# A change to a kernel

A Trainium2 kernel in raw Bass. Each change is traced through the code before it is run; then its result is given, and at the end why.

## The inputs

From the reference program:

~~~python
kernel_name = 'mk_flamingo_gated_d1_seqx_r4_35d3f4'
~~~

The reference program's inputs, by name, type and shape:

~~~text
x: float32 [32, 128, 512]
ctx_2048: float32 [32, 128, 512]
g_xattn: float32 [1]
g_ffn: float32 [1]
L0_xattn_Wi: float32 [1536, 16]
L0_xattn_bi: float32 [16]
L0_xattn_Wf: float32 [1536, 16]
L0_xattn_bf: float32 [16]
L0_xattn_ln_scale: float32 [512]
L0_ffn_W_r: float32 [8, 512]
L0_ffn_b_r: float32 [8]
L0_ffn_W1: float32 [2048, 512]
L0_ffn_b1: float32 [2048]
L0_ffn_W2: float32 [512, 2048]
L0_ffn_b2: float32 [512]
L0_ffn_A1: float32 [8, 8, 512]
L0_ffn_B1: float32 [8, 2048, 8]
L0_ffn_A2: float32 [8, 8, 2048]
L0_ffn_B2: float32 [8, 512, 8]
~~~

## The kernel

This version passes the check below. Parts that the changes do not touch are left out, as marked.

~~~python
from contextlib import ExitStack
import concourse.bass as bass
from concourse import mybir
F32 = mybir.dt.float32
F16 = mybir.dt.float16
ALU = mybir.AluOpType
ACT = mybir.ActivationFunctionType
AX = mybir.AxisListType.X
P = 128
WS = 64.0
LORA = 2.0
EPS_LN = 1e-5
EPS = 1e-6
class Count:
    def __init__(self, sem, per):
        self.sem, self.per = sem, per
    def at(self, n, k):
        return n * self.per + k
def past(n):
    return not isinstance(n, int) or n >= 0
def apart(eng, n, passed):
    if not isinstance(n, int):
        eng.sem_inc(passed.sem)
def flamingo_kernel(nc, x, ctx_tok, ctx_T, gx, gf, wgate, bgate, lnscale, w1t, w2t, b1c, b2, a1r, br, b1lo, a2t, b2lo,
                    out):
    NB, S, D = x.shape
    NP = NB // 2
    DC = D // P
    NH = wgate.shape[2] // 2
    DH = D // NH
    FF = w1t.shape[1]
    FC = FF // P
    NS = FC // 2
    NE = br.shape[0]
    R64 = b1lo.shape[0]
    RK = R64 // NE
    T = 2 * S
    HB = 2 * NH
    NR = 8
    SC = float(DH) ** -0.5
    AC = R64 + NE
# ... lines 42 to 46 left out
    with ExitStack() as ctx:
        def sb(name, shape, dt=F32):
            return ctx.enter_context(nc.sbuf_tensor(name, shape, dt))
        def cnt(name, per):
            return Count(ctx.enter_context(nc.semaphore(name)), per)
        Y = [ctx.enter_context(nc.psum_tensor(f"y{b}", [P, D], F32)) for b in range(2)]
        U = ctx.enter_context(nc.psum_tensor("u_lora", [P, 512], F32))
        H = [ctx.enter_context(nc.psum_tensor(f"hid{b}", [P, 512], F32)) for b in range(2)]
        R = [ctx.enter_context(nc.psum_tensor(f"ring{b}", [P, 512], F32)) for b in range(2)]
        G = ctx.enter_context(nc.psum_tensor("gates_av", [P, 512], F32))
        w1 = [sb(f"w1_{i}", [P, DC, FF], F16) for i in "hl"]
        w2 = [sb(f"w2_{i}", [P, FC, D], F16) for i in "hl"]
        b1w = [sb(f"b1w_{i}", [P, FF], F16) for i in "hl"]
        a2 = sb("a2", [P, FC, 2, R64], F16)
        a1 = [sb(f"a1_{i}", [P, DC, AC], F16) for i in "hl"]
        b2w = [sb(f"b2w_{i}", [P, D], F16) for i in "hl"]
        wgs = [sb(f"wg_{i}", [P, 2 * DC, 2 * NH], F16) for i in "hl"]
        b1s = sb("b1s", [P, FC])
        bg = sb("bg", [P, 4 * NH])
        lnsg = sb("lnsg", [P, D])
        b2g = sb("b2g", [P, D])
        brb = sb("brb", [P, 2, NE])
        tg = sb("tg", [P, 4])
        ident = sb("ident", [P, P])
# ... lines 71 to 80 left out
        vin = sb("vin", [P, 2, D])
        vaug = [sb(f"vaug_{i}", [P, 2, NH, DH + 1], F16) for i in "hl"]
        qn = sb("qn", [P, 2, D])
        qT = [sb(f"qT_{i}", [P, DC, 2, P], F16) for i in "hl"]
        gb = sb("gb", [P, 4 * NH])
        gt = sb("gt", [P, 4, HB])
        aT = sb("aT", [HB, P])
        MT = sb("MT", [HB, P])
        FM = sb("FM", [HB, P])
        em = sb("em", [HB, P])
        emt = sb("emt", [P, HB])
        acol = sb("acol", [P, HB])
        decay = sb("decay", [P, 2, NH, P])
        Ct = sb("Ct", [P, 2, 4, P])
        Cs = [sb(f"C_{i}", [P, 4, 4, P], F16) for i in "hl"]
        u = sb("u", [P, HB, DH + 1])
        uc = sb("uc", [P, 2, D])
# ... lines 98 to 100 left out
        x1 = sb("x1", [P, 2, D])
# ... lines 102 to 110 left out
        ohs = sb("ohs", [P, 2, NE])
        c2 = sb("c2", [P, 2])
        u1s = sb("u1s", [P, 2 * NE, RK])
        zf = sb("zf", [P, 2, 2 * NE, RK])
        zsp = sb("zsp", [P, 4, 2, R64], F16)
        zs = sb("zs", [P, 2, T], F16)
        rb = sb("rb", [P, T])
        hid = sb("hid01", [P, 2, 2, 512])
        gv = [sb(f"gv_{i}", [P, 2, 2, 512], F16) for i in "hl"]
        uv = sb("uv", [P, 4, 2 * NE, RK])
        wg = uv[:, :, :, :].rearrange("p a b c -> p (a b c)")[:, 0:3 * DC * 2 * NH].rearrange("p (c h) -> p c h", h=2 * NH)
        z2sp = sb("z2sp", [P, 2, 2, R64], F16)
        z2s = sb("z2s", [P, 2, P], F16)
        xoo = sb("xoo", [P, 4, D])
        mscr = nc.dram_tensor("mscr", (HB, P), F32, kind="Internal").ap()
        stage = [hid[:, :, :, :].rearrange("p a b c -> p (a b c)"), xoo[:, :, :].rearrange("p a b -> p (a b)"),
                 sb("stage", [P, FF])[:, :]]
        SB = len(stage)
        ld_c = cnt("ld_c", 0)
        ld_x, ld_k, ld_v, ld_r = cnt("ld_x", 16), cnt("ld_k", 16), cnt("ld_v", 16), cnt("ld_r", 16)
        ld_w = [cnt(f"ld_w{i}", 0) for i in range(SB)]
        w_hi, w_lo = cnt("w_hi", 0), cnt("w_lo", 0)
        m_wr, st_o = cnt("m_wr", 16), cnt("st_o", 16)
        m_bc = [cnt(f"m_bc{b}", 16) for b in range(2)]
        passed = cnt("passed", 0)
        c_pool, c_dve, c_act = cnt("c_pool", 0), cnt("c_dve", 0), cnt("c_act", 0)
        cp_k, cp_v = cnt("cp_k", 2), cnt("cp_v", 2)
        ln1, rs1, q_nd = cnt("ln1", 3), cnt("rs1", 2), cnt("q_nd", 2)
        qt_p, qt_h, qt_l = cnt("qt_p", 2), cnt("qt_h", 2), cnt("qt_l", 2)
        gat_p, gat_s, gat_e, lf_d, lf_p = cnt("gat_p", 1), cnt("gat_s", 2), cnt("gat_e", 2), cnt("lf_d", 1), cnt("lf_p", 1)
        mx_d = cnt("mx_d", 4)
        em_a, em_p, em_s = cnt("em_a", 1), cnt("em_p", 1), cnt("em_s", 1)
        dec_a, dec_g = cnt("dec_a", 4), cnt("dec_g", 4)
        qk_p, c_d, c_hi, c_lo = cnt("qk_p", 8), cnt("c_d", 8), cnt("c_hi", 8), cnt("c_lo", 8)
        av_p, av_s = cnt("av_p", 4), cnt("av_s", 4)
        po_d = [cnt(f"po_d{b}", 9) for b in range(2)]
        po_a = [cnt(f"po_a{b}", 2) for b in range(2)]
        po_g = [cnt(f"po_g{b}", 1) for b in range(2)]
        ln2, rs2, xn_d = cnt("ln2", 3), cnt("rs2", 2), cnt("xn_d", 2)
        xt_p, xt_h, xt_l = cnt("xt_p", 2), cnt("xt_h", 2), cnt("xt_l", 2)
        ro_p, ro_d, ro_e, z_p, z_s = cnt("ro_p", 1), cnt("ro_d", 23), cnt("ro_e", 1), cnt("z_p", 2), cnt("z_s", 2)
        base_p, g0_a, del_p, g1_a = cnt("base_p", NS), cnt("g0_a", 2 * NS), cnt("del_p", NS), cnt("g1_a", 2 * NS)
        v_d_, g_d_, hi_a, lo_d = cnt("v_d", NS), cnt("g_d", NS), cnt("hi_a", 2 * NS), cnt("lo_d", 2 * NS)
        w2_p = cnt("w2_p", NS)
        z2_d, z2_p, z2_s, y_p, y_d = cnt("z2_d", 6), cnt("z2_p", 1), cnt("z2_s", 1), cnt("y_p", 1), cnt("y_d", 2)
        xo_d = cnt("xo_d", 3)
        block = ctx.enter_context(nc.Block())
        NCONST = 9
        jobs = []
        for c in range(DC):
            jobs.append(([(w1t[c * P:(c + 1) * P, :], 0, P, 0, FF)], [(0, FF, WS, [w[:, c, :] for w in w1])]))
        for c in range(4):
            n = FC // 4
            src = w2t[c * n * P:(c + 1) * n * P, :].rearrange("(k p) d -> p k d", p=P)
# ... lines 165 to 176 left out
        WSLOT = {(-2, 5): (0,), (-2, 6): (1,), (-1, 0): (2, 3), (-1, 1): (4,), (-1, 2): (5, 6), (-1, 5): (7,),
                 (-1, 6): (8,), (-1, 7): (9,)}
        def staged(j, c0, c1_, dst):
            v = stage[j % SB][:, c0:c1_]
            return v if len(dst[0].shape) == 2 else v.rearrange("p (k r) -> p k r", r=dst[0].shape[2])
        def bc2(ap):
            return ap.unsqueeze(1).to_broadcast([P, 2, ap.shape[1]])
        def unit(j):
            return decay[:, j // 2, 8 * (j % 2):8 * (j % 2) + 8, :]
        def steps(eng, body):
            body(-2)
            body(-1)
            body(0)
            with eng.Fori(1, NP - 2) as t:
                body(t)
            body(NP - 2)
            body(NP - 1)
            body(NP)
        def ok(n):
            return not isinstance(n, int) or 0 <= n < NP
        @block.sync
        def _(sp):
            def load_x(n):
                if past(n - 1):
                    sp.wait_ge(q_nd.sem, q_nd.at(n - 1, 2))
                sp.dma_start(xin[:, :, :], x_d[n]).then_inc(ld_x.sem, 16)
            def load(n):
                if past(n - 1):
                    sp.wait_ge(cp_k.sem, cp_k.at(n - 1, 2))
                sp.dma_start(kin[:, :, :], k_d[n]).then_inc(ld_k.sem, 16)
                if past(n - 1):
                    sp.wait_ge(cp_v.sem, cp_v.at(n - 1, 2))
                sp.dma_start(vin[:, :, :], v_d[n]).then_inc(ld_v.sem, 16)
            def weights(j):
                if j >= SB:
                    sp.wait_ge(w_hi.sem, sum(parts[:j - SB + 1]))
                    sp.wait_ge(w_lo.sem, sum(parts[:j - SB + 1]))
                for src, p0, p1, c0, c1_ in jobs[j][0]:
                    dst = stage[j % SB][p0:p1, c0:c1_]
                    if len(src.shape) == 3:
                        dst = dst.rearrange("p (a b) -> p a b", b=src.shape[2])
                    sp.dma_start(dst, src).then_inc(ld_w[j % SB].sem, 16)
            def spread_m(n):
                sp.wait_ge(mx_d.sem, mx_d.at(n, 3))
                if past(n - 1):
                    sp.wait_ge(m_bc[1].sem, m_bc[1].at(n - 1, 16))
                sp.dma_start(mscr, MT[:, :]).then_inc(m_wr.sem, 16)
                sp.wait_ge(m_wr.sem, m_wr.at(n, 16))
                for b in range(2):
                    if past(n - 1):
                        sp.wait_ge(c_d.sem, c_d.at(n - 1, 4 * b + 4))
                    sp.dma_start(decay[:, b, :, :].rearrange("p h s -> p (h s)"),
                                 mscr[b * NH:(b + 1) * NH, :].rearrange("h s -> (h s)").partition_broadcast(P))\
                        .then_inc(m_bc[b].sem, 16)
            def body(t):
                u_, m, p = t - 1, t + 1, t + 2
                if isinstance(t, int) and t == -2:
                    load_x(0)
                    load(0)
                    sp.dma_start(wg, wgate).then_inc(ld_c.sem, 16)
                    sp.dma_start(bg[:, :], bgate.partition_broadcast(P)).then_inc(ld_c.sem, 16)
                    sp.dma_start(tg[:, 0:1], gx.partition_broadcast(P)).then_inc(ld_c.sem, 16)
                    sp.dma_start(tg[:, 1:2], gf.partition_broadcast(P)).then_inc(ld_c.sem, 16)
                    sp.dma_start(lnsg[:, :], lnscale.partition_broadcast(P)).then_inc(ld_c.sem, 16)
                    sp.dma_start(b2g[:, :], b2.partition_broadcast(P)).then_inc(ld_c.sem, 16)
                    sp.dma_start(brb[:, 0, :], br.partition_broadcast(P)).then_inc(ld_c.sem, 16)
                    sp.dma_start(brb[:, 1, :], br.partition_broadcast(P)).then_inc(ld_c.sem, 16)
                    sp.dma_start(b1s[:, :], b1c).then_inc(ld_c.sem, 16)
                    for j in range(5):
                        weights(j)
                    return
                if ok(p):
                    load_x(p)
                if ok(m):
                    spread_m(m)
                    if past(m - 1):
                        sp.wait_ge(po_d[1].sem, po_d[1].at(m - 1, 9))
                    sp.dma_start(xres[:, :, :], x_d[m]).then_inc(ld_r.sem, 16)
                if ok(p):
                    load(p)
                if isinstance(t, int) and t == -1:
                    for j in range(5, len(jobs)):
                        weights(j)
                if ok(u_):
                    sp.wait_ge(y_d.sem, y_d.at(u_, 2))
                    sp.dma_start(o_d[u_], xoo[:, 2:4, :]).then_inc(st_o.sem, 16)
# ... lines 263 to 265 left out
        def _(pool):
            def causal(m, j0):
                for j in (j0, j0 + 1):
                    pool.wait_ge(dec_a.sem, dec_a.at(m, j + 1))
                    apart(pool, m, passed)
                    d = unit(j)
                    pool.affine_select(out=d, in_=d, compare_op=ALU.is_ge, fill=0.0, base=0,
                                       pattern=[[0, 8], [1, P]], channel_multiplier=-1).then_inc(dec_g.sem, 1)
            def body(t):
                m, p = t + 1, t + 2
                if isinstance(t, int) and t == -2:
                    for tile, v in ((ident, 0.0), (tri, 1.0), (ntri, -1.0), (mhalf, -0.5), (euler, 2.718281828459045)):
                        pool.memset(tile[:, :], v).then_inc(c_pool.sem, 1)
                    for part, v in ((vaug[0], 1.0), (vaug[1], 0.0)):
                        pool.memset(part[:, :, :, DH:DH + 1], v).then_inc(c_pool.sem, 1)
                    for e in range(NE):
                        pool.memset(rev[:, :, e:e + 1], float(NE - e)).then_inc(c_pool.sem, 1)
                    pool.wait_ge(c_pool.sem, 7 + NE)
                    pool.affine_select(out=ident[:, :], in_=ident[:, :], compare_op=ALU.not_equal, fill=1.0, base=0,
                                       pattern=[[-1, P]], channel_multiplier=1).then_inc(c_pool.sem, 1)
                    for tile in (tri, ntri):
                        pool.affine_select(out=tile[:, :], in_=tile[:, :], compare_op=ALU.is_ge, fill=0.0, base=0,
                                           pattern=[[1, P]], channel_multiplier=-1).then_inc(c_pool.sem, 1)
                    pool.wait_ge(c_pool.sem, 10 + NE)
                    pool.tensor_copy(identh[:, :], ident[:, :]).then_inc(c_pool.sem, 1)
                if ok(m):
                    if past(m - 1):
                        pool.wait_ge(av_p.sem, av_p.at(m - 1, 4))
                    apart(pool, m - 1, passed)
                    pool.wait_ge(ld_v.sem, ld_v.at(m, 16))
                    apart(pool, m, passed)
                    v4 = vin[:, :, :].rearrange("p b (h e) -> p b h e", e=DH)
# ... lines 298 to 308 left out
                if ok(p):
                    pool.wait_ge(ln1.sem, ln1.at(p, 3))
                    apart(pool, p, passed)
                    pool.tensor_scalar(rv[:, 0, 0, :], bn[:, 0, :, 7], EPS_LN, None, ALU.add).then_inc(rs1.sem, 1)
                    pool.wait_ge(rs1.sem, rs1.at(p, 1))
                    apart(pool, p, passed)
# ... lines 315 to 317 left out
                if ok(p):
# ... lines 319 to 325 left out
                    apart(pool, p, passed)
                    pool.tensor_tensor(kT[1][:, :, :], kin[:, :, :], kT[0][:, :, :], ALU.subtract).then_inc(cp_k.sem, 1)
                if ok(m):
                    for b in range(2):
# ... lines 330 to 334 left out
                    apart(pool, m, passed)
                    pool.tensor_scalar(rv[:, 1, 0, :], bn[:, 1, :, 7], EPS_LN, None, ALU.add).then_inc(rs2.sem, 1)
                    pool.wait_ge(rs2.sem, rs2.at(m, 1))
                    apart(pool, m, passed)
# ... lines 339 to 341 left out
        def _(act):
            def gelu(n, i, second):
                done, src = (g1_a, del_p) if second else (g0_a, base_p)
                act.wait_ge(src.sem, src.at(n, i + 1))
                if not second:
                    prior = (n, i - 2) if i >= 2 else (n - 1, i - 2 + NS)
                    if past(prior[0]):
                        act.wait_ge(lo_d.sem, lo_d.at(prior[0], 2 * prior[1] + 2))
                for k in range(2):
                    act.activation(hid[:, int(second), i % 2, k * T:(k + 1) * T], H[i % 2][:, k * T:(k + 1) * T],
                                   ACT.Gelu_apprx_tanh, bias=b1s[:, 2 * i + k:2 * i + k + 1], scale=1.0 / WS)\
                        .then_inc(done.sem, 1)
            def evacuate(m, g):
                act.wait_ge(av_p.sem, av_p.at(m, g + 1))
                if g % 2 == 0 and past(m - 1):
                    act.wait_ge(po_d[g // 2].sem, po_d[g // 2].at(m - 1, 5))
                dst = u[:, (g // 2) * NH:(g // 2 + 1) * NH, :].rearrange("p (c q) e -> p q c e", q=4)
                act.activation(dst[:, 2 * (g % 2):2 * (g % 2) + 2],
                               G[:, 0:8 * (DH + 1)].rearrange("p (q c e) -> p q c e", q=2, c=4),
                               ACT.Copy).then_inc(av_s.sem, 1)
            def hi(n, i):
                act.wait_ge(v_d_.sem, v_d_.at(n, i + 1))
                prior = (n, i - 2) if i >= 2 else (n - 1, i - 2 + NS)
                if past(prior[0]):
                    act.wait_ge(w2_p.sem, w2_p.at(prior[0], prior[1] + 1))
                act.activation(gv[0][:, i % 2, 1, :], hid[:, 1, i % 2, :], ACT.Copy).then_inc(hi_a.sem, 1)
                act.wait_ge(g_d_.sem, g_d_.at(n, i + 1))
                act.activation(gv[0][:, i % 2, 0, :], hid[:, 0, i % 2, :], ACT.Copy).then_inc(hi_a.sem, 1)
            def squares(m, b):
                hs = slice(b * NH, (b + 1) * NH)
                act.wait_ge(po_d[b].sem, po_d[b].at(m, 2))
                act.activation(st[:, 2, hs], st[:, 1, hs], ACT.Square, bias=EPS ** 1.5, scale=EPS ** 0.5)\
                    .then_inc(po_a[b].sem, 1)
                act.wait_ge(po_d[b].sem, po_d[b].at(m, 4))
                act.activation(u[:, hs, 0:DH], uc[:, b, :].rearrange("p (h e) -> p h e", e=DH), ACT.Square)\
                    .then_inc(po_a[b].sem, 1)
            def decays(m, js):
                half = m_bc[js[0] // 2]
                act.wait_ge(half.sem, half.at(m, 16))
                if js[0] == 0:
                    act.wait_ge(mx_d.sem, mx_d.at(m, 4))
                for j in js:
                    for h in range(8):
                        d = unit(j)[:, h, :]
                        last = act.activation(d, d, ACT.Exp, bias=acol[:, 8 * j + h:8 * j + h + 1], scale=-1.0)
                    last.then_inc(dec_a.sem, 1)
            def c_high(m, r0):
                for r in (r0, r0 + 1):
                    act.wait_ge(c_d.sem, c_d.at(m, r + 1))
                    if r >= 4:
                        act.wait_ge(av_p.sem, av_p.at(m, r // 2 - 1))
                    elif past(m - 1):
                        act.wait_ge(av_p.sem, av_p.at(m - 1, r // 2 + 3))
                    act.activation(Cs[0][:, r % 4], Ct[:, r % 2], ACT.Copy).then_inc(c_hi.sem, 1)
            def weights(j):
                act.wait_ge(ld_w[j % SB].sem, 16 * sum(len(jobs[i][0]) for i in range(j % SB, j + 1, SB)))
                for c0, c1_, s, dst in jobs[j][1]:
                    act.activation(dst[0], staged(j, c0, c1_, dst), ACT.Copy, scale=s).then_inc(w_hi.sem, 1)
            def body(t):
# ... lines 401 to 404 left out
                for i in range(NS):
# ... lines 406 to 468 left out
                    if i == 6 and ok(p):
# ... lines 470 to 472 left out
                        act.wait_ge(gat_e.sem, gat_e.at(p, 1))
                        act.activation(gt[:, 2, :], gt[:, 1, :], ACT.Ln, bias=1.0).then_inc(gat_e.sem, 1)
                    if isinstance(t, int) and t < 0:
                        for j in WSLOT.get((t, i), ()):
                            weights(j)
                if ok(m):
                    for b in range(2):
                        act.wait_ge(xt_p.sem, xt_p.at(m, b + 1))
                        if past(m - 1):
                            act.wait_ge(base_p.sem, base_p.at(m - 1, NS))
                        act.activation(xT[0][:, :, b * P:(b + 1) * P],
                                       R[b][:, :].rearrange("p (c s) -> p c s", c=DC), ACT.Copy).then_inc(xt_h.sem, 1)
            steps(act, body)
        @block.vector
        def _(dve):
            tt, ts, stt = dve.tensor_tensor, dve.tensor_scalar, dve.scalar_tensor_tensor
            def combine(n, i):
                h0, h1 = hid[:, 0, i % 2, :], hid[:, 1, i % 2, :]
                dve.wait_ge(g1_a.sem, g1_a.at(n, 2 * i + 2))
                if i == 0:
                    dve.wait_ge(z_s.sem, z_s.at(n, 2))
                pair = "p (k t) -> p k t"
                tt(h1.rearrange(pair, k=2), h1.rearrange(pair, k=2), bc2(rb[:, :]), ALU.mult).then_inc(v_d_.sem, 1)
                dve.wait_ge(v_d_.sem, v_d_.at(n, i + 1))
                tt(h0, h0, h1, ALU.add).then_inc(g_d_.sem, 1)
                dve.wait_ge(hi_a.sem, hi_a.at(n, 2 * i + 1))
                tt(gv[1][:, i % 2, 1, :], h1, gv[0][:, i % 2, 1, :], ALU.subtract).then_inc(lo_d.sem, 1)
                dve.wait_ge(g_d_.sem, g_d_.at(n, i + 1))
                dve.wait_ge(hi_a.sem, hi_a.at(n, 2 * i + 2))
                tt(gv[1][:, i % 2, 0, :], h0, gv[0][:, i % 2, 0, :], ALU.subtract).then_inc(lo_d.sem, 1)
            def decayed(m, r0):
                for r in (r0, r0 + 1):
# ... lines 505 to 511 left out
                    stt(Ct[:, r % 2], R[r % 2][:, :].rearrange("p (c s) -> p c s", c=4), SC, d,
                        ALU.mult, ALU.mult).then_inc(c_d.sem, 1)
                for r in (r0, r0 + 1):
                    dve.wait_ge(c_hi.sem, c_hi.at(m, r + 1))
                    tt(Cs[1][:, r % 4], Ct[:, r % 2], Cs[0][:, r % 4], ALU.subtract).then_inc(c_lo.sem, 1)
            def center(m, b):
                hs = slice(b * NH, (b + 1) * NH)
                done = po_d[b]
                dve.wait_ge(av_s.sem, av_s.at(m, 2 * b + 2))
                dve.wait_ge(em_s.sem, em_s.at(m, 1))
                stt(st[:, 0, hs], u[:, hs, DH], -1.0, u[:, hs, DH], ALU.mult, ALU.max).then_inc(done.sem, 1)
                dve.wait_ge(done.sem, done.at(m, 1))
                tt(st[:, 1, hs], st[:, 0, hs], emt[:, hs], ALU.max).then_inc(done.sem, 1)
                dve.tensor_reduce(st[:, 3, hs], u[:, hs, 0:DH], AX, ALU.add).then_inc(done.sem, 1)
                dve.wait_ge(done.sem, done.at(m, 3))
                if b == 0 and past(m - 1):
                    dve.wait_ge(xt_p.sem, xt_p.at(m - 1, 2))
                stt(uc[:, b, :].rearrange("p (h e) -> p h e", e=DH), st[:, 3, hs].unsqueeze(2).to_broadcast([P, NH, DH]),
                    -1.0 / DH, u[:, hs, 0:DH], ALU.mult, ALU.add).then_inc(done.sem, 1)
            def spread(m, b):
                hs = slice(b * NH, (b + 1) * NH)
                done = po_d[b]
                dve.wait_ge(po_a[b].sem, po_a[b].at(m, 2))
                dve.tensor_reduce(st[:, 6, hs], u[:, hs, 0:DH], AX, ALU.add).then_inc(done.sem, 1)
                dve.wait_ge(done.sem, done.at(m, 5))
                stt(st[:, 4, hs], st[:, 6, hs], 1.0 / DH, st[:, 2, hs], ALU.mult, ALU.add).then_inc(done.sem, 1)
                tt(uc[:, b, :], uc[:, b, :], lnsg[:, :], ALU.mult).then_inc(done.sem, 1)
            def finish(m, b):
                done = po_d[b]
                dve.wait_ge(po_g[b].sem, po_g[b].at(m, 1))
                dve.wait_ge(done.sem, done.at(m, 7))
                v = uc[:, b, :].rearrange("p (h e) -> p h e", e=DH)
                tt(v, v, st[:, 5, b * NH:(b + 1) * NH].unsqueeze(2).to_broadcast([P, NH, DH]), ALU.mult)\
                    .then_inc(done.sem, 1)
                dve.wait_ge(done.sem, done.at(m, 8))
                dve.wait_ge(ld_r.sem, ld_r.at(m, 16))
                tt(x1[:, b, :], uc[:, b, :], xres[:, b, :], ALU.add).then_inc(done.sem, 1)
                dve.wait_ge(done.sem, done.at(m, 9))
                dve.bn_stats(bn[:, 1, b, 0:6], x1[:, b, :]).then_inc(ln2.sem, 1)
            def router(n, tail):
                both = rt[:, 2:2 + 4 * NE].rearrange("p (i n) -> p i n", i=2)
                oh0 = both[:, 0, :].rearrange("p (b e) -> p b e", b=2)
                ohd = both[:, 1, :].rearrange("p (b e) -> p b e", b=2)
                k = [19 if tail else 0]
                def step(ins, fence=True):
                    ins.then_inc(ro_d.sem, 1)
                    k[0] += 1
                    if fence:
                        dve.wait_ge(ro_d.sem, ro_d.at(n, k[0]))
                def be(i):
                    return mx[:, i, :].unsqueeze(2).to_broadcast([P, 2, NE])
                if tail:
                    dve.wait_ge(ro_e.sem, ro_e.at(n, 1))
                    step(dve.tensor_reduce(mx[:, 4, :], pe_[:, 0:2 * NE].rearrange("p (b e) -> p b e", b=2), AX, ALU.add))
                    step(dve.reciprocal(mx[:, 5, :], mx[:, 4, :]))
                    step(ts(rt[:, 0:2], mx[:, 5, :], tg[:, 1:2], None, ALU.mult), False)
                    step(stt(c2[:, :], pe_[:, 2 * NE:2 * NE + 2], 1.0, mx[:, 5, :], ALU.add, ALU.mult))
                    assert k[0] == ro_d.per
                    return
                ps = R[0][:, 0:2 * AC].rearrange("p (b k) -> p b k", b=2)
                dve.wait_ge(ro_p.sem, ro_p.at(n, 1))
                step(ts(u1s[:, :, :].rearrange("p (b e) r -> p b (e r)", b=2), ps[:, :, 0:R64], 1.0 / WS, None, ALU.mult), False)
                step(stt(lg[:, :, :], ps[:, :, R64:AC], 1.0 / WS, brb[:, :, :], ALU.mult, ALU.add))
                step(dve.tensor_reduce(mx[:, 0, :], lg[:, :, :], AX, ALU.max))
                step(tt(eq[:, :, :], lg[:, :, :], be(0), ALU.is_equal))
                step(tt(eq[:, :, :], eq[:, :, :], rev[:, :, :], ALU.mult))
                step(dve.tensor_reduce(mx[:, 1, :], eq[:, :, :], AX, ALU.max))
                step(tt(oh0, eq[:, :, :], be(1), ALU.is_equal))
                step(stt(l2[:, :, :], oh0, -1e30, lg[:, :, :], ALU.mult, ALU.add))
                step(dve.tensor_reduce(mx[:, 2, :], l2[:, :, :], AX, ALU.max))
                step(tt(eq[:, :, :], l2[:, :, :], be(2), ALU.is_equal), False)
                step(tt(ex[:, 0:2 * NE].rearrange("p (b e) -> p b e", b=2), lg[:, :, :], be(0), ALU.subtract), False)
                step(tt(ex[:, 2 * NE:2 * NE + 2], mx[:, 2, :], mx[:, 0, :], ALU.subtract))
                step(tt(eq[:, :, :], eq[:, :, :], rev[:, :, :], ALU.mult))
                step(dve.tensor_reduce(mx[:, 3, :], eq[:, :, :], AX, ALU.max))
                step(tt(ohs[:, :, :], eq[:, :, :], be(3), ALU.is_equal))
                step(tt(ohd, ohs[:, :, :], oh0, ALU.subtract))
                step(tt(zf[:, :, :, :], u1s[:, :, :].unsqueeze(1).to_broadcast([P, 2, 2 * NE, RK]),
                        both.unsqueeze(3).to_broadcast([P, 2, 2 * NE, RK]), ALU.mult))
                zfv = zf[:, :, :, :].rearrange("p i (b e) r -> p (i b) (e r)", b=2)
                step(dve.tensor_copy(zsp[:, :, 0, :], zfv))
                step(tt(zsp[:, :, 1, :], zfv, zsp[:, :, 0, :], ALU.subtract))
                assert k[0] == 19
            def weights(j):
                done = sum(parts[:j])
                for i, (c0, c1_, s, dst) in enumerate(jobs[j][1]):
                    dve.wait_ge(w_hi.sem, done + i + 1)
                    stt(dst[1], staged(j, c0, c1_, dst), s, dst[0], ALU.mult, ALU.subtract).then_inc(w_lo.sem, 1)
            def body(t):
                u_, m, p = t - 1, t + 1, t + 2
                for i in range(NS):
                    if i == 1 and ok(u_):
                        dve.wait_ge(w2_p.sem, w2_p.at(u_, NS))
                        flat = "p (b e) r -> p b (e r)"
                        masks = rtk[:, 2:2 + 4 * NE].unsqueeze(2).to_broadcast([P, 4 * NE, RK])
# ... lines 607 to 614 left out
                        stt(masked, uv[:, 2:4].rearrange("p i n r -> p (i n) r"), 1.0 / WS, masks,
                            ALU.mult, ALU.mult).then_inc(z2_d.sem, 1)
                        dve.wait_ge(z2_d.sem, z2_d.at(u_, 3))
                        tt(uv[:, 2], uv[:, 0], uv[:, 1], ALU.add).then_inc(z2_d.sem, 1)
# ... lines 619 to 652 left out
                    if i == 0:
                        if ok(u_):
                            combine(u_, NS - 1)
                        if ok(t):
                            if isinstance(t, int) and t == 0:
                                dve.wait_ge(c_pool.sem, 11 + NE)
                            router(t, False)
                        if ok(p):
                            dve.wait_ge(ld_x.sem, ld_x.at(p, 16))
                            for b in range(2):
                                dve.bn_stats(bn[:, 0, b, 0:6], xin[:, b, :]).then_inc(ln1.sem, 1)
                            dve.wait_ge(ln1.sem, ln1.at(p, 2))
                            if past(p - 1):
                                dve.wait_ge(rs1.sem, rs1.at(p - 1, 2))
# ... lines 667 to 673 left out
                    if i == 7 and ok(p):
                        dve.wait_ge(lf_p.sem, lf_p.at(p, 1))
                        dve.tensor_copy(aT[:, :], G[0:HB, 64:192]).then_inc(mx_d.sem, 1)
                        dve.wait_ge(mx_d.sem, mx_d.at(p, 1))
                        if past(p - 1):
# ... lines 679 to 682 left out
                        if past(p - 1):
                            dve.wait_ge(em_a.sem, em_a.at(p - 1, 1))
                        tt(FM[:, :], G[0:HB, 192:320], MT[:, :], ALU.add).then_inc(mx_d.sem, 1)
                        if past(p - 1):
                            dve.wait_ge(dec_a.sem, dec_a.at(p - 1, 4))
                        tt(acol[:, :], G[:, 320:352], gb[:, 0:HB], ALU.add).then_inc(mx_d.sem, 1)
                    if i == 3 and ok(m):
                        decayed(m, 2)
# ... lines 691 to 713 left out
                    if i == 6 and ok(p):
                        dve.wait_ge(gat_e.sem, gat_e.at(p, 2))
                        stt(gt[:, 3, :], gb[:, HB:], 0.0, gt[:, 2, :], ALU.min, ALU.subtract).then_inc(lf_d.sem, 1)
                    if isinstance(t, int) and t == -2 and i == 4:
                        dve.wait_ge(c_act.sem, 1)
                        ts(lnsg[:, :], lnsg[:, :], tg[:, 2:3], None, ALU.mult).then_inc(c_dve.sem, 1)
                        ts(b2g[:, :], b2g[:, :], tg[:, 3:4], None, ALU.mult).then_inc(c_dve.sem, 1)
                        ts(tg[:, 1:2], tg[:, 3:4], 1.0 / WS, None, ALU.mult).then_inc(c_dve.sem, 1)
                        tt(wg[:, DC:2 * DC, :], wg[:, DC:2 * DC, :], wg[:, 2 * DC:3 * DC, :], ALU.add).then_inc(c_dve.sem, 1)
                        dve.wait_ge(c_dve.sem, 4)
                        ts(wgs[0][:, :, :], wg[:, 0:2 * DC, :], WS, None, ALU.mult).then_inc(c_dve.sem, 1)
                        dve.wait_ge(c_dve.sem, 5)
                        stt(wgs[1][:, :, :], wg[:, 0:2 * DC, :], WS, wgs[0][:, :, :], ALU.mult, ALU.subtract)\
# ... lines 727 to 730 left out
                if ok(m):
                    for b in range(2):
                        dve.wait_ge(xt_h.sem, xt_h.at(m, b + 1))
                        sl = slice(b * P, (b + 1) * P)
                        tt(xT[1][:, :, sl], R[b][:, :].rearrange("p (c s) -> p c s", c=DC), xT[0][:, :, sl],
                           ALU.subtract).then_inc(xt_l.sem, 1)
            steps(dve, body)
        @block.tensor
        def _(pe):
            def mm(out_, l, r, start, stop=False):
                return pe.matmul(out_, l, r, start=start, stop=stop, skip_group_check=True)
            def base(n, i):
                prior = (n, i - 2) if i >= 2 else (n - 1, i - 2 + NS)
                if past(prior[0]):
                    pe.wait_ge(g1_a.sem, g1_a.at(prior[0], 2 * prior[1] + 2))
                for k in range(2):
                    f = 2 * i + k
                    for c in range(DC):
                        for a, b in ((0, 0), (0, 1), (1, 0)):
                            mm(H[i % 2][:, k * T:(k + 1) * T], w1[a][:, c, f * P:(f + 1) * P], xT[b][:, c, :],
                               start=(k == 0 and c == 0 and a == 0 and b == 0))
            def lora(n, i, which, done):
                for k in range(2):
                    f = 2 * i + k
                    for a in range(2):
                        last = mm(H[i % 2][:, k * T:(k + 1) * T], b1w[a][:, f * P:(f + 1) * P], zs[:, which, :],
                                  start=False, stop=(a == 1))
                last.then_inc(done.sem, 1)
            def delta(n, i):
                pe.wait_ge(g0_a.sem, g0_a.at(n, 2 * i + 2))
                lora(n, i, 1, del_p)
            def lora2(i, k, b, what):
                f = 2 * i + k
                tok = slice(k * T + b * P, k * T + (b + 1) * P)
                o = (2 * what + b) * 2 * R64
                for a, w in ((0, 0), (0, 1), (1, 0)):
                    l = gv[a][:, i % 2, what, tok]
                    if w == 0:
                        last = mm(U[:, o:o + (2 - a) * R64], l, a2[:, f, 0:2 - a, :].rearrange("p a r -> p (a r)"),
                                  start=(what == 1 and i == 0 and k == 0 and b == 0 and a == 0))
                    if what == 0:
                        last = mm(Y[b][:, :], l, w2[w][:, f, :], start=(i == 0 and k == 0 and a == 0 and w == 0))
                return last
            def piece(i, k, b):
                lora2(i, k, b, 1)
                return lora2(i, k, b, 0)
            def second(n, i):
                pe.wait_ge(lo_d.sem, lo_d.at(n, 2 * i + 1))
                for k in range(2):
                    for b in range(2):
                        lora2(i, k, b, 1)
                pe.wait_ge(lo_d.sem, lo_d.at(n, 2 * i + 2))
                for k in range(2):
                    for b in range(2):
                        if i == 0 and k == 0 and past(n - 1):
                            pe.wait_ge(y_d.sem, y_d.at(n - 1, b + 1))
                        last = lora2(i, k, b, 0)
                last.then_inc(w2_p.sem, 1)
            def body(t):
                u_, m, p = t - 1, t + 1, t + 2
                if isinstance(t, int) and t == -2:
                    pe.wait_ge(c_pool.sem, 11 + NE)
                if isinstance(t, int) and t == 0:
                    pe.wait_ge(w_hi.sem, sum(parts[:-1]))
                    pe.wait_ge(w_lo.sem, sum(parts[:-1]))
                for i in range(NS):
                    if ok(t) and i > 1:
# ... lines 798 to 805 left out
                    if i == 3 and ok(m):
                        pe.wait_ge(em_a.sem, em_a.at(m, 1))
                        apart(pe, m, passed)
                        pe.transpose(G[:, 480:512], em[:, :], ident[0:HB, 0:HB]).then_inc(em_p.sem, 1)
                    if i == 4 and ok(m):
                        products(m, 0)
                        scores(m, 4, t)
                    if i == 0:
# ... lines 814 to 817 left out
                        if ok(t):
                            pe.wait_ge(xt_l.sem, xt_l.at(t, 2))
                            for b in range(2):
                                for c in range(DC):
                                    for a, w in ((0, 0), (0, 1), (1, 0)):
                                        last = mm(R[0][:, b * AC:(b + 1) * AC], xT[a][:, c, b * P:(b + 1) * P],
                                                  a1[w][:, c, :], start=(c == 0 and a == 0 and w == 0),
                                                  stop=(c == DC - 1 and a == 1))
                            last.then_inc(ro_p.sem, 1)
                            base(t, 0)
                            base(t, 1)
                        if ok(u_):
                            pe.wait_ge(lo_d.sem, lo_d.at(u_, 2 * NS))
                            piece(NS - 1, 0, 0)
                        if ok(t):
                            pe.wait_ge(ro_d.sem, ro_d.at(t, 19))
                            for j in range(4):
                                last = pe.transpose(R[1][:, j * R64:(j + 1) * R64].bitcast(F16)[:, 0:P],
                                                    zsp[:, j].rearrange("p a r -> p (a r)"), identh[:, :])
                            last.then_inc(z_p.sem, 1)
                        if ok(u_):
                            piece(NS - 1, 0, 1)
                        if ok(t):
                            pe.wait_ge(z_s.sem, z_s.at(t, 1))
                            if isinstance(t, int) and t == 0:
                                pe.wait_ge(w_hi.sem, sum(parts))
                                pe.wait_ge(w_lo.sem, sum(parts))
                            lora(t, 0, 0, base_p)
                            lora(t, 1, 0, base_p)
                            pe.wait_ge(ro_e.sem, ro_e.at(t, 1))
                            for b in range(2):
                                last = pe.transpose(R[1][:, T + b * P:T + (b + 1) * P],
                                                    pe_[:, 2 * NE + b:2 * NE + b + 1].to_broadcast([P, P]), ident[:, :])
                            last.then_inc(z_p.sem, 1)
                        if ok(u_):
                            piece(NS - 1, 1, 0)
                    elif i == 1:
                        if ok(t):
                            delta(t, 0)
                        if ok(u_):
                            piece(NS - 1, 1, 1).then_inc(w2_p.sem, 1)
                    else:
                        if ok(t):
                            delta(t, i - 1)
                        if i == 2 and ok(u_):
                            pe.wait_ge(z2_s.sem, z2_s.at(u_, 1))
                            for b in range(2):
                                for a in range(2):
                                    last = mm(Y[b][:, :], z2s[:, b, :], b2w[a][:, :], start=False, stop=(a == 1))
                            last.then_inc(y_p.sem, 1)
                        if i == 4 and ok(m):
                            products(m, 1)
                        if i == 5 and ok(m):
                            products(m, 3)
                        if i == 5 and ok(p):
                            for b in range(2):
# ... lines 874 to 876 left out
                                for c in range(DC):
                                    last = pe.transpose(R[b][:, c * P:(c + 1) * P], qn[:, b, c * P:(c + 1) * P], ident[:, :])
                                last.then_inc(qt_p.sem, 1)
                        if i == 2 and ok(m):
                            scores(m, 0, t)
# ... lines 882 to 933 left out
            def products(m, g):
# ... lines 935 to 939 left out
                for r in (2 * g, 2 * g + 1):
                    pe.wait_ge(c_lo.sem, c_lo.at(m, r + 1))
                    for c in range(4):
                        o = ((r % 2) * 4 + c) * (DH + 1)
                        for a, w in ((0, 0), (0, 1), (1, 0)):
                            last = mm(G[:, o:o + DH + 1], Cs[a][:, r % 4, c, :], vaug[w][:, r // 4, 4 * c + r % 4, :],
                                      start=(a == 0 and w == 0), stop=(a == 1))
                last.then_inc(av_p.sem, 1)
            steps(pe, body)
def kernel(x, ctx_2048, g_xattn, g_ffn, L0_xattn_Wi, L0_xattn_bi, L0_xattn_Wf, L0_xattn_bf, L0_xattn_ln_scale,
# ... lines 950 to 955 left out
    A = np.asarray
# ... lines 957 to 960 left out
    arrays = {
        "x": A(x),
        "ctx_tok": ctx,
        "ctx_T": ctx.reshape(nb // 2, 2 * s, d).transpose(0, 2, 1),
        "gx": A(g_xattn), "gf": A(g_ffn),
        "wgate": wgate.reshape(-1, 128, wgate.shape[1]).transpose(1, 0, 2),
        "bgate": np.concatenate([A(L0_xattn_bi)] * 2 + [A(L0_xattn_bf)] * 2),
        "lnscale": A(L0_xattn_ln_scale),
        "w1t": A(L0_ffn_W1).T, "w2t": A(L0_ffn_W2).T,
        "b1c": A(L0_ffn_b1).reshape(-1, 128).T, "b2": A(L0_ffn_b2),
        "a1r": np.concatenate([A(L0_ffn_A1).reshape(e * r, d).T, A(L0_ffn_W_r).T], axis=1),
        "br": A(L0_ffn_b_r),
        "b1lo": A(L0_ffn_B1).transpose(0, 2, 1).reshape(e * r, f),
        "a2t": A(L0_ffn_A2).reshape(e * r, f).T,
        "b2lo": A(L0_ffn_B2).transpose(0, 2, 1).reshape(e * r, d),
    }
    nc = bacc.Bacc("TRN2", target_bir_lowering=False, num_devices=1)
    ins, args = {}, []
    for name, a in arrays.items():
        a = np.ascontiguousarray(a)
        ins["in_" + name] = a
        args.append(nc.dram_tensor("in_" + name, a.shape, mb.dt.from_np(a.dtype), kind="ExternalInput").ap())
    args.append(nc.dram_tensor("out_0", A(x).shape, mb.dt.float32, kind="ExternalOutput").ap())
# ... lines 984 to 987 left out
~~~

## The check

Each version is built for the chip and then run in the instruction-level simulator with its race detector on. The run must end, and the outputs must be finite and agree with the reference within bounds. A version can fail by a data race, a semaphore race, a deadlock, NaN or inf, wrong values, a read of memory that it has not written, or a refusal by the build. The simulator fills memory that was never written with NaN and refuses most reads of bytes that still belong to an earlier tile.

## Change 1, to the kernel above

~~~diff
--- before.py
+++ after.py
@@ -61,7 +61,6 @@
         a1 = [sb(f"a1_{i}", [P, DC, AC], F16) for i in "hl"]
         b2w = [sb(f"b2w_{i}", [P, D], F16) for i in "hl"]
         wgs = [sb(f"wg_{i}", [P, 2 * DC, 2 * NH], F16) for i in "hl"]
-        b1s = sb("b1s", [P, FC])
         bg = sb("bg", [P, 4 * NH])
         lnsg = sb("lnsg", [P, D])
         b2g = sb("b2g", [P, D])
@@ -84,10 +83,10 @@
         qT = [sb(f"qT_{i}", [P, DC, 2, P], F16) for i in "hl"]
         gb = sb("gb", [P, 4 * NH])
         gt = sb("gt", [P, 4, HB])
-        aT = sb("aT", [HB, P])
         MT = sb("MT", [HB, P])
         FM = sb("FM", [HB, P])
         em = sb("em", [HB, P])
+        aT = em
         emt = sb("emt", [P, HB])
         acol = sb("acol", [P, HB])
         decay = sb("decay", [P, 2, NH, P])
@@ -114,6 +113,7 @@
         zf = sb("zf", [P, 2, 2 * NE, RK])
         zsp = sb("zsp", [P, 4, 2, R64], F16)
         zs = sb("zs", [P, 2, T], F16)
+        zb = sb("zb", [P, 2, T], F16)
         rb = sb("rb", [P, T])
         hid = sb("hid01", [P, 2, 2, 512])
         gv = [sb(f"gv_{i}", [P, 2, 2, 512], F16) for i in "hl"]
@@ -126,6 +126,8 @@
         stage = [hid[:, :, :, :].rearrange("p a b c -> p (a b c)"), xoo[:, :, :].rearrange("p a b -> p (a b)"),
                  sb("stage", [P, FF])[:, :]]
         SB = len(stage)
+        b1r = [x1[:, :, :].rearrange("p a b -> p (a b)"), uc[:, :, :].rearrange("p a b -> p (a b)")]
+        b1t = u[:, :, :].rearrange("p h e -> p (h e)")[:, 0:FF // 2]
         ld_c = cnt("ld_c", 0)
         ld_x, ld_k, ld_v, ld_r = cnt("ld_x", 16), cnt("ld_k", 16), cnt("ld_v", 16), cnt("ld_r", 16)
         ld_w = [cnt(f"ld_w{i}", 0) for i in range(SB)]
@@ -133,6 +135,7 @@
         m_wr, st_o = cnt("m_wr", 16), cnt("st_o", 16)
         m_bc = [cnt(f"m_bc{b}", 16) for b in range(2)]
         passed = cnt("passed", 0)
+        ld_b, c_b1 = cnt("ld_b", 0), cnt("c_b1", 0)
         c_pool, c_dve, c_act = cnt("c_pool", 0), cnt("c_dve", 0), cnt("c_act", 0)
         cp_k, cp_v = cnt("cp_k", 2), cnt("cp_v", 2)
         ln1, rs1, q_nd = cnt("ln1", 3), cnt("rs1", 2), cnt("q_nd", 2)
@@ -148,14 +151,15 @@
         po_g = [cnt(f"po_g{b}", 1) for b in range(2)]
         ln2, rs2, xn_d = cnt("ln2", 3), cnt("rs2", 2), cnt("xn_d", 2)
         xt_p, xt_h, xt_l = cnt("xt_p", 2), cnt("xt_h", 2), cnt("xt_l", 2)
+        z_d = cnt("z_d", 1)
         ro_p, ro_d, ro_e, z_p, z_s = cnt("ro_p", 1), cnt("ro_d", 23), cnt("ro_e", 1), cnt("z_p", 2), cnt("z_s", 2)
-        base_p, g0_a, del_p, g1_a = cnt("base_p", NS), cnt("g0_a", 2 * NS), cnt("del_p", NS), cnt("g1_a", 2 * NS)
+        base_p, g0_a, del_p, g1_a = cnt("base_p", NS), cnt("g0_a", NS), cnt("del_p", NS), cnt("g1_a", NS)
         v_d_, g_d_, hi_a, lo_d = cnt("v_d", NS), cnt("g_d", NS), cnt("hi_a", 2 * NS), cnt("lo_d", 2 * NS)
         w2_p = cnt("w2_p", NS)
         z2_d, z2_p, z2_s, y_p, y_d = cnt("z2_d", 6), cnt("z2_p", 1), cnt("z2_s", 1), cnt("y_p", 1), cnt("y_d", 2)
         xo_d = cnt("xo_d", 3)
         block = ctx.enter_context(nc.Block())
-        NCONST = 9
+        NCONST = 8
         jobs = []
         for c in range(DC):
             jobs.append(([(w1t[c * P:(c + 1) * P, :], 0, P, 0, FF)], [(0, FF, WS, [w[:, c, :] for w in w1])]))
@@ -241,7 +245,9 @@
                     sp.dma_start(b2g[:, :], b2.partition_broadcast(P)).then_inc(ld_c.sem, 16)
                     sp.dma_start(brb[:, 0, :], br.partition_broadcast(P)).then_inc(ld_c.sem, 16)
                     sp.dma_start(brb[:, 1, :], br.partition_broadcast(P)).then_inc(ld_c.sem, 16)
-                    sp.dma_start(b1s[:, :], b1c).then_inc(ld_c.sem, 16)
+                    for h, part in enumerate(b1r):
+                        for row in (R64, R64 + 32):
+                            sp.dma_start(part[row:row + 1, :], b1c[:, h * FF // 2:(h + 1) * FF // 2]).then_inc(ld_b.sem, 16)
                     for j in range(5):
                         weights(j)
                     return
@@ -288,6 +294,30 @@
                                            pattern=[[1, P]], channel_multiplier=-1).then_inc(c_pool.sem, 1)
                     pool.wait_ge(c_pool.sem, 10 + NE)
                     pool.tensor_copy(identh[:, :], ident[:, :]).then_inc(c_pool.sem, 1)
+                    pool.wait_ge(c_pool.sem, 11 + NE)
+                    pool.memset(b1w[1][R64:P, :], 0.0).then_inc(c_b1.sem, 1)
+                    pool.wait_ge(c_b1.sem, 1)
+                    pool.memset(zb[R64:P, :, :], 0.0).then_inc(c_b1.sem, 1)
+                    pool.wait_ge(c_b1.sem, 2)
+                    pool.memset(zb[R64:R64 + 1, 0, :], 1.0).then_inc(c_b1.sem, 1)
+                    pool.wait_ge(c_b1.sem, 3)
+                    pool.memset(zb[R64 + 32:R64 + 33, 0, :], 1.0).then_inc(c_b1.sem, 1)
+                    pool.wait_ge(c_b1.sem, 4)
+                    pool.wait_ge(ld_b.sem, 16 * 4)
+                    done = 4
+                    for h, part in enumerate(b1r):
+                        cols = slice(h * FF // 2, (h + 1) * FF // 2)
+                        hi_row, lo_row = slice(R64, R64 + 1), slice(R64 + 32, R64 + 33)
+                        low = gv[0][:, :, :, :].rearrange("p a b c -> p (a b c)")[lo_row, cols]
+                        pool.tensor_scalar(b1w[1][hi_row, cols], part[hi_row, :], WS, None, ALU.mult).then_inc(c_b1.sem, 1)
+                        pool.wait_ge(c_b1.sem, done + 1)
+                        pool.tensor_scalar(low, part[lo_row, :], WS, None, ALU.mult).then_inc(c_b1.sem, 1)
+                        pool.wait_ge(c_b1.sem, done + 2)
+                        pool.tensor_scalar(b1t[lo_row, :], part[lo_row, :], WS, None, ALU.mult).then_inc(c_b1.sem, 1)
+                        pool.wait_ge(c_b1.sem, done + 3)
+                        pool.tensor_tensor(b1w[1][lo_row, cols], b1t[lo_row, :], low, ALU.subtract).then_inc(c_b1.sem, 1)
+                        done += 4
+                        pool.wait_ge(c_b1.sem, done)
                 if ok(m):
                     if past(m - 1):
                         pool.wait_ge(av_p.sem, av_p.at(m - 1, 4))
@@ -347,12 +377,12 @@
                     prior = (n, i - 2) if i >= 2 else (n - 1, i - 2 + NS)
                     if past(prior[0]):
                         act.wait_ge(lo_d.sem, lo_d.at(prior[0], 2 * prior[1] + 2))
-                for k in range(2):
-                    act.activation(hid[:, int(second), i % 2, k * T:(k + 1) * T], H[i % 2][:, k * T:(k + 1) * T],
-                                   ACT.Gelu_apprx_tanh, bias=b1s[:, 2 * i + k:2 * i + k + 1], scale=1.0 / WS)\
-                        .then_inc(done.sem, 1)
+                act.activation(hid[:, int(second), i % 2, :], H[i % 2][:, :], ACT.Gelu_apprx_tanh, scale=1.0 / WS)\
+                    .then_inc(done.sem, 1)
             def evacuate(m, g):
                 act.wait_ge(av_p.sem, av_p.at(m, g + 1))
+                if isinstance(m, int) and m == 0 and g == 0:
+                    act.wait_ge(c_b1.sem, 12)
                 if g % 2 == 0 and past(m - 1):
                     act.wait_ge(po_d[g // 2].sem, po_d[g // 2].at(m - 1, 5))
                 dst = u[:, (g // 2) * NH:(g // 2 + 1) * NH, :].rearrange("p (c q) e -> p q c e", q=4)
@@ -488,7 +518,7 @@
             tt, ts, stt = dve.tensor_tensor, dve.tensor_scalar, dve.scalar_tensor_tensor
             def combine(n, i):
                 h0, h1 = hid[:, 0, i % 2, :], hid[:, 1, i % 2, :]
-                dve.wait_ge(g1_a.sem, g1_a.at(n, 2 * i + 2))
+                dve.wait_ge(g1_a.sem, g1_a.at(n, i + 1))
                 if i == 0:
                     dve.wait_ge(z_s.sem, z_s.at(n, 2))
                 pair = "p (k t) -> p k t"
@@ -526,6 +556,8 @@
                 dve.wait_ge(done.sem, done.at(m, 3))
                 if b == 0 and past(m - 1):
                     dve.wait_ge(xt_p.sem, xt_p.at(m - 1, 2))
+                if isinstance(m, int) and m == 0 and b == 0:
+                    dve.wait_ge(c_b1.sem, 12)
                 stt(uc[:, b, :].rearrange("p (h e) -> p h e", e=DH), st[:, 3, hs].unsqueeze(2).to_broadcast([P, NH, DH]),
                     -1.0 / DH, u[:, hs, 0:DH], ALU.mult, ALU.add).then_inc(done.sem, 1)
             def spread(m, b):
@@ -594,9 +626,11 @@
                 assert k[0] == 19
             def weights(j):
                 done = sum(parts[:j])
+                rows = slice(0, R64 if j == len(jobs) - 1 else P)
                 for i, (c0, c1_, s, dst) in enumerate(jobs[j][1]):
                     dve.wait_ge(w_hi.sem, done + i + 1)
-                    stt(dst[1], staged(j, c0, c1_, dst), s, dst[0], ALU.mult, ALU.subtract).then_inc(w_lo.sem, 1)
+                    stt(dst[1][rows], staged(j, c0, c1_, dst)[rows], s, dst[0][rows], ALU.mult, ALU.subtract)\
+                        .then_inc(w_lo.sem, 1)
             def body(t):
                 u_, m, p = t - 1, t + 1, t + 2
                 for i in range(NS):
@@ -657,6 +691,11 @@
                             if isinstance(t, int) and t == 0:
                                 dve.wait_ge(c_pool.sem, 11 + NE)
                             router(t, False)
+                            dve.wait_ge(z_p.sem, z_p.at(t, 1))
+                            if past(t - 1):
+                                dve.wait_ge(del_p.sem, del_p.at(t - 1, NS))
+                            dve.tensor_copy(zb[0:R64, :, :].rearrange("p a b -> p (a b)"),
+                                            R[1][0:R64, 0:T].bitcast(F16)[:, 0:2 * T]).then_inc(z_d.sem, 1)
                         if ok(p):
                             dve.wait_ge(ld_x.sem, ld_x.at(p, 16))
                             for b in range(2):
@@ -742,7 +781,7 @@
             def base(n, i):
                 prior = (n, i - 2) if i >= 2 else (n - 1, i - 2 + NS)
                 if past(prior[0]):
-                    pe.wait_ge(g1_a.sem, g1_a.at(prior[0], 2 * prior[1] + 2))
+                    pe.wait_ge(g1_a.sem, g1_a.at(prior[0], prior[1] + 1))
                 for k in range(2):
                     f = 2 * i + k
                     for c in range(DC):
@@ -753,11 +792,11 @@
                 for k in range(2):
                     f = 2 * i + k
                     for a in range(2):
-                        last = mm(H[i % 2][:, k * T:(k + 1) * T], b1w[a][:, f * P:(f + 1) * P], zs[:, which, :],
+                        last = mm(H[i % 2][:, k * T:(k + 1) * T], b1w[a][:, f * P:(f + 1) * P], (zs, zb)[a][:, which, :],
                                   start=False, stop=(a == 1))
                 last.then_inc(done.sem, 1)
             def delta(n, i):
-                pe.wait_ge(g0_a.sem, g0_a.at(n, 2 * i + 2))
+                pe.wait_ge(g0_a.sem, g0_a.at(n, i + 1))
                 lora(n, i, 1, del_p)
             def lora2(i, k, b, what):
                 f = 2 * i + k
@@ -839,7 +878,9 @@
                             piece(NS - 1, 0, 1)
                         if ok(t):
                             pe.wait_ge(z_s.sem, z_s.at(t, 1))
+                            pe.wait_ge(z_d.sem, z_d.at(t, 1))
                             if isinstance(t, int) and t == 0:
+                                pe.wait_ge(c_b1.sem, 12)
                                 pe.wait_ge(w_hi.sem, sum(parts))
                                 pe.wait_ge(w_lo.sem, sum(parts))
                             lora(t, 0, 0, base_p)
@@ -967,7 +1008,7 @@
         "bgate": np.concatenate([A(L0_xattn_bi)] * 2 + [A(L0_xattn_bf)] * 2),
         "lnscale": A(L0_xattn_ln_scale),
         "w1t": A(L0_ffn_W1).T, "w2t": A(L0_ffn_W2).T,
-        "b1c": A(L0_ffn_b1).reshape(-1, 128).T, "b2": A(L0_ffn_b2),
+        "b1c": A(L0_ffn_b1).reshape(1, -1), "b2": A(L0_ffn_b2),
         "a1r": np.concatenate([A(L0_ffn_A1).reshape(e * r, d).T, A(L0_ffn_W_r).T], axis=1),
         "br": A(L0_ffn_b_r),
         "b1lo": A(L0_ffn_B1).transpose(0, 2, 1).reshape(e * r, f),
~~~

### Trace

1. The diff, hunk by hunk.
 - `b1s` goes. `aT = em` replaces its own buffer. `zb` [P, 2, T] F16 is added.
 - `b1r` views `x1` and `uc`; `b1t` views the first FF/2 columns of `u`.
 - Semaphores `ld_b`, `c_b1` and `z_d` are new. `g0_a` and `g1_a` go from 2*NS to NS per trip. NCONST is 8.
 - SP: four one-row loads into rows R64 and R64+32 of `x1` and `uc`.
 - Pool, t = -2: memsets of `b1w[1]` and `zb`, then the bias split, using `gv[0]` and `b1t` as scratch.
 - ACT: one 512-column Gelu without bias; `evacuate` waits `c_b1`.
 - DVE: `combine` count, a `c_b1` wait in `center`, low halves limited to `rows`, and a copy of R[1] into `zb`.
 - PE: new counts, `(zs, zb)[a]` as moving operand, waits on `z_d` and `c_b1`. Host: `b1c` becomes (1, FF).

2. Sizes. `Y` is [P, D] in one 2 KiB bank and `hid` stages FF columns, so D = 512, FF = 2048, FC = 16, NS = 8. `U` offsets `(2 * what + b) * 2 * R64` fill 512 columns, so R64 = 64. The transposes fill T = 256 fp32 columns at 4 * R64, so S = 128. The bias rows are therefore 64 and 96, both quadrant starts, and R64:P starts at 64 with 64 rows. Each operand of a Pool instruction uses the same rows. Each half is 1024 columns, which equals 2*D for `x1` and `uc`, and is below 32*33 = 1056 for `u`.

3. Is the arithmetic the same? `lora` with a = 0 uses `b1w[0]` with `zs`: high weight by both halves of z. With a = 1 it uses `b1w[1]` with `zb`: rows 0:64 are low weight by high z, row 64 adds fp16(64*b1), row 96 adds the remainder. Only low-by-low is lost, which is negligible. For `which` = 1 the rows 64:128 of `zb` are zero, so `delta` does not add the bias again, and it stays in H for the second Gelu. Scale 1/WS restores b1. Rows 65:96 and 97:128 are zero on both sides through the two memsets, so no NaN meets a zero.

4. Pool counts. Four memsets give `c_b1` 1 to 4, each waited. `ld_b` gets four increments of 16, and the wait is `16 * 4`. Half 0 runs 5, 6, 7, 8; half 1 runs 9 to 12. Every dependent read follows a wait, including `low` and `b1t` before the subtract. The final value 12 matches the three waits elsewhere. Pool waits only on itself and SP here, so nothing can circle back. Pool touches SBUF only.

5. Borrowed memory. `u` is first overwritten by `evacuate(0, 0)`, which has `act.wait_ge(c_b1.sem, 12)`. `uc` is first written in `center(0, 0)` behind the same wait, and `x1` in `finish`, later on the DVE queue. `gv[0]` is written by `hi(0, 0)`, which waits `v_d_`; that follows `g1_a`, `del_p`, and PE's first `lora`, which waits `c_b1` 12. The chain closes it. Any earlier writer of these buffers would lie in left-out lines.

6. Last weight job. PE takes `sum(parts[:-1])` at t = 0 and `sum(parts)` right before `lora`, so the last job is `b1w`. DVE now writes only rows 0:64 of `b1w[1]`; Pool owns 64:128. Those are disjoint partitions, and PE waits for both `w_lo` and `c_b1`. For other jobs `rows` is 0:128, as before.

7. Does `aT = em` break? The write for p at i = 7 must follow PE's read of em for m = p - 1. DVE waits `lf_p.at(p, 1)`; `lf_d` for p is made at i = 6 and PE transposed em(m) at i = 3 of the same trip. The Trainium skill states that matmuls start and complete in program order, and a transpose is a matmul there, so `lf_p` covers that read. In the other direction, FM reads MT, so its `mx_d` count 3 follows the scan that reads aT; em is computed from FM. The ACT line that writes em is left out, as are the scan lines, but the data path needs count 3. At t = -2 there is no earlier em.

8. Gelu counts. `delta` waits `g0_a.at(n, i + 1)`, `base` and `combine` wait `g1_a` likewise; one increment per call, 8 per trip. For i = 0 in trip n, `base` waits `(n - 1) * 8 + 7`, the count after unit 6. Unit 7: 8. Consistent. The whole-bank Gelu reads both halves after `src`, which fires after both k, so it sees complete sums. The input is 512 columns and the output slice 512.

9. Could the new DVE wait deadlock? At i = 0 DVE has issued `combine(u_, 7)` and `router(t, False)`, then waits `z_p.at(t, 1)`. PE needs `xt_l` (end of the previous DVE body), `g1_a` for units 6 and 7 of t - 1 (ACT), `lo_d.at(u_, 16)` (from that combine) and `ro_d` 19 (from that router). All are issued before the wait. `del_p.at(t - 1, 8)` precedes unit 7's `g1_a`, which combine already took. At t = 0 the earlier weight jobs were finished in the -1 body. PE then waits `z_d`, which DVE delivers. No cycle.

10. `zb` and R[1]. The four transposes write R[1] columns 0:256 as 512 fp16; rows 0:64 are the high half, and j runs (i, b), matching `zb`'s [2, T]. The overwrite of `zb` follows `del_p` of the last unit of t - 1, which is its last reader. PE's next write to R[1], columns T onward, follows `z_s` and `z_d`, so no PE write meets the DVE read. The second `z_p` increment also comes after that wait, so the count is unambiguous.

11. One question remains: ACT's copy into `zs`, signalled by `z_s`, must read the same R[1] after the same `z_p`, and nothing orders it against DVE's copy. The ACT lines are left out. The Trainium skill says two engines on one bank and quadrant collide on silicon, reads against reads included. The bytes are only read, so there is no conflict over values; whether the check's detector flags two reads of a bank is not settled by the printed lines. This stays open as the main risk.

12. Constants and space. Remaining `ld_c` loads are wg, bg, two tg, lnsg, b2g and two brb: 8, matching NCONST. SBUF changes by +1024 - 64 - 512 = +448 bytes per partition; declarations are left out, so the total cannot be formed. Gelu with no bias has the same form as the existing bias-less Square call.

13. Weighing: counts, borrowed buffers, the alias and the bias algebra all close. The riskiest new access is DVE's read of R[1]; its conflict with PE's later write is closed by `pe.wait_ge(z_d.sem, z_d.at(t, 1))`, while the simultaneous ACT read is harmless to values but could be named a bank conflict. The forecast is a pass, with that conflict as the most likely way to fail.

Verdict before the run: it passes the check (chance of passing: 74 in 100).

### Result

The version failed with a data race.

~~~text
PsumBankConflict: PSUM bank conflict (core 0): Activation READ(ring1) and the earlier DVE READ(ring1) both use PSUM bank 6, partitions 0-31, and nothing orders them: the earlier instruction is DVE instruction #110 and engine Activation is only synchronized with DVE instructions through #109.
Prior Instruction I-1586 : DVE TensorCopy wait:S[z_p]>=1 out=[dt.float16@zb_set:[[512, 64], [1, 512]]] in=[dt.float16@ring1_set:[[1024, 64], [1, 512]]]  update:S[z_d]++1
Current Instruction I-615 : ACT Activation wait:S[z_p]>=1 out=[dt.float16@zs_set:[[512, 128], [1, 512]]] in=[dt.float16@ring1_set:[[1024, 128], [1, 512]], 0, 1, 0] func=ActivationFunctionType.Copy  update:S[z_s]++1
~~~

## Trying a fix

Step 11 already names this fault: DVE #110 (I-1586, the new `zb` copy) and the ACT copy I-615 into `zs` both read `ring1`, bank 6, after `z_p` alone. DVE must also wait for ACT's `z_s`, count 1, before copying.

~~~diff
--- before.py
+++ after.py
@@ -693,4 +693,5 @@
                             router(t, False)
                             dve.wait_ge(z_p.sem, z_p.at(t, 1))
+                            dve.wait_ge(z_s.sem, z_s.at(t, 1))
                             if past(t - 1):
                                 dve.wait_ge(del_p.sem, del_p.at(t - 1, NS))
~~~

The DVE read now starts after ACT's read has completed. PE holds the second `z_p` behind `z_d`, so ACT's second `z_s` increment cannot come early and every count stays. The new risk is a circle, if a left-out ACT line before the `zs` copy waits for later DVE work; that seems unlikely. Nothing after this point of the first trip was reported on, so the `aT = em` alias or another later access could still fail. Chance of passing: 82 in 100.

The patched version passed the check.

The run confirms that the added `z_s` wait cures the reported conflict and that no circle arises, a point on which the forecast guessed at left-out ACT lines. The patched version was not run on a chip. The wait orders the two copies; `zb` and the bias rows stay. The reverse order, ACT waiting for `z_d`, would be another place, on a left-out line.

## Why change 1 failed

The rule comes from the Trainium skill's page on PSUM: two engines may not access one bank and quadrant at the same time, two reads included, so they need an order between them. Before the change the printed DVE reads of `R[1]`, in `decayed` and for `xT[1]`, were of other contents of the bank; no printed DVE read took the transposed z that ACT copies into `zs`.

On the chip the result could be wrong too: the page measured ScalarE-read with VectorE-read on one bank and quadrant raising `PSUM_COLLISION` on 20 of 20 executes when the streams overlapped, with wrong data mostly returned. Overlap in this kernel is not run.

The trace in hindsight. Step 11 found the pair and cited the right rule, then undid it with "The bytes are only read, so there is no conflict over values". That was assumed; the page reports that colliding readers mostly get wrong data. Step 13 repeats it as "harmless to values" and forecasts a pass.

Step 10 asked only about PE's later write to the bank and closed on `z_s` and `z_d`, which order that write after each read but do not order the two reads against each other. Its `del_p` wait orders the reuse of `zb` alone. The patched version keeps both of these waits and adds the missing edge. Step 9's search for a circle was made without that edge, and the passing run shows none with it. Step 4's claim that every dependent Pool read follows a wait holds by the printed lines, and step 12's +448 bytes recounts correctly.

To carry over. When a change adds an engine's read of a PSUM bank, look for a chain of waits that orders it, either way round, against each access of another engine to the same bank and quadrant: reads against reads conflict too.
